# A change to a kernel

A Trainium2 kernel in Tile for eight cores. Each change is traced through the code before it is run; then its result is given, and at the end why.

## The inputs

From the reference program:

~~~python
kernel_name = 'mk_adj_preln_d2_adj_r2_da2dc6'
_drawn_inputs = setup_float32
def setup_float32(seed: int=0):
    np.random.seed(seed)
    _w = jnp.asarray
    def _rec_inputs():
        import jax
        import jax.numpy as jnp
        _gk = jax.random.key(0)
        x = -0.0002037 + 1 * jax.random.normal(jax.random.fold_in(_gk, 1), (5000, 128), jnp.float32)
        _a = jax.random.bernoulli(jax.random.fold_in(_gk, 2), 0.0004, (5000, 5000))
        _a = jnp.logical_or(_a, jnp.swapaxes(_a, -1, -2))
        _a = jnp.logical_or(_a, jnp.eye(5000, dtype=bool))
        _af = _a.astype(jnp.float32)
        adj = _af
        return (x, adj)
    x, adj = _rec_inputs()
    def _L0_gnn_setup():
        import jax, jax.numpy as jnp
        import numpy as np
        N = 5000
        F = 128
        C = 16
        AL = 0.1
        EPS = 1e-12
        key = jax.random.key(0)
        k1, k2, k3, k4 = jax.random.split(key, 4)
        A = (jax.random.uniform(k1, (N, N)) > 0.99).astype(jnp.float32)
        x = jax.random.normal(k2, (N, F), dtype=jnp.float32)
        h0 = jax.random.normal(k3, (N, F), dtype=jnp.float32)
        labels = jax.random.randint(k4, (N,), 0, C)
        y = jax.nn.one_hot(labels, C, dtype=jnp.float32)
        return {'input': x, 'A': A, 'h0': h0, 'y': y}
    _L0_gnn_all = _L0_gnn_setup()
    _L0_gnn_in = {k: v for k, v in _L0_gnn_all.items() if k in ('h0', 'y')}
    del _L0_gnn_all
    def _L1_gnn_setup():
        import jax, jax.numpy as jnp
        import numpy as np
        N = 5000
        NFEAT = 128
        NHID = 128
        key = jax.random.key(0)
        k1, k2, k3, k4 = jax.random.split(key, 4)
        x = jax.random.normal(k1, (N, NFEAT), dtype=jnp.float32)
        adj = jax.random.uniform(k2, (N, N), dtype=jnp.float32)
        stdv = 1.0 / np.sqrt(NHID)
        weight = jax.random.uniform(k3, (2 * NFEAT, NHID), dtype=jnp.float32, minval=-stdv, maxval=stdv)
        bias = jax.random.uniform(k4, (NHID,), dtype=jnp.float32, minval=-stdv, maxval=stdv)
        return {'x': x, 'adj': adj, 'weight': weight, 'bias': bias}
    _L1_gnn_all = _L1_gnn_setup()
    _L1_gnn_in = {k: v for k, v in _L1_gnn_all.items() if k in ('weight', 'bias')}
    del _L1_gnn_all
    return {'x': x, 'adj': adj, 'L0_gnn_h0': _L0_gnn_in['h0'], 'L0_gnn_y': _L0_gnn_in['y'], 'L1_gnn_weight': _L1_gnn_in['weight'], 'L1_gnn_bias': _L1_gnn_in['bias']}
def setup_float32(seed=0):
    import zlib
    import numpy as np
    out = dict(_drawn_inputs(seed))
    spreads = {}
    factors = {'L1_gnn_bias': 3.172}
    for name, (base, spread) in spreads.items():
        noise = np.random.default_rng([zlib.crc32(name.encode()), seed]).standard_normal(out[name].shape)
        drawn = base * np.exp(spread * noise) if base else spread * noise
        out[name] = jnp.asarray(drawn.astype(out[name].dtype))
    for name, factor in factors.items():
        out[name] = (out[name] * factor).astype(out[name].dtype)
    return out
def setup_inputs():
    return {k: jnp.asarray(v).astype(jnp.bfloat16) for k, v in setup_float32(0).items()}
~~~

## The kernel

This version passes the check below.

~~~python
from concourse import mybir, bass
from concourse.expressions import smin
from concourse.kernels.custom_comms.mesh import tile_mesh_allgather_device
BF = mybir.dt.bfloat16
F32 = mybir.dt.float32
ALU = mybir.AluOpType
ACTF = mybir.ActivationFunctionType
N = 5000
F = 128
P = 128
NB = 40
NC = 5
GROUPS = [list(range(8))]
TAIL0 = N - 640
def input_shard_spec():
    return {}
def kernel(tc, ins, outs):
    nc = tc.nc
    x, adj, h0, y = ins["x"], ins["adj"], ins["L0_gnn_h0"], ins["L0_gnn_y"]
    w, bias = ins["L1_gnn_weight"], ins["L1_gnn_bias"]
    out = outs[0]
    def row0(eng):
        pid = eng.partition_id()
        return eng.snap(smin(pid * 640, N - 640))
    rs = row0(nc.sync)
    ra = row0(nc.scalar)
    import contextlib
    with contextlib.ExitStack() as es:
        cp = es.enter_context(tc.sbuf_pool(name="const", bufs=1))
        wk = es.enter_context(tc.sbuf_pool(name="work", bufs=2))
        yyp = es.enter_context(tc.psum_pool(name="yyp", bufs=2))
        acp = es.enter_context(tc.psum_pool(name="acp", bufs=2))
        ident = cp.tile([P, P], BF, name="ident")
        cmat = cp.tile([P, P], BF, name="cmat")
        nc.gpsimd.memset(ident[:], 0.0)
        nc.gpsimd.affine_select(out=ident[:], in_=ident[:], compare_op=ALU.not_equal, fill=1.0,
                                base=0, pattern=[[-1, P]], channel_multiplier=1)
        nc.gpsimd.memset(cmat[:], -1.0 / F)
        nc.gpsimd.affine_select(out=cmat[:], in_=cmat[:], compare_op=ALU.not_equal, fill=1.0 - 1.0 / F,
                                base=0, pattern=[[-1, P]], channel_multiplier=1)
        invf = cp.tile([P, 1], BF, name="invf")
        nc.gpsimd.memset(invf[:], 1.0 / F)
        ones = cp.tile([P, 1], BF, name="ones")
        nc.gpsimd.memset(ones[:], 1.0)
        eps = cp.tile([P, 1], F32, name="eps")
        nc.gpsimd.memset(eps[:], 1e-5)
        ynat = cp.tile([P, NB, 16], BF, name="ynat")
        nc.scalar.dma_start(out=ynat[:, 0:35, :], in_=y[0:4480, :].rearrange("(b p) c -> p b c", p=P))
        nc.scalar.dma_start(out=ynat[:, 35:40, :], in_=y[TAIL0:N, :].rearrange("(b p) c -> p b c", p=P))
        yown = cp.tile([P, NC, 16], BF, name="yown")
        nc.scalar.dma_start(out=yown[:], in_=y[bass.ds(ra, 640), :].rearrange("(b p) c -> p b c", p=P))
        wsb = cp.tile([P, 2, F], BF, name="wsb")
        nc.scalar.dma_start(out=wsb[:], in_=w[:, :].rearrange("(k p) f -> p k f", p=P))
        bsb = cp.tile([1, F], BF, name="bsb")
        nc.scalar.dma_start(out=bsb[:], in_=bias[:].rearrange("(o f) -> o f", o=1))
        xo = cp.tile([P, NC, F], BF, name="xo")
        nc.scalar.dma_start(out=xo[:], in_=x[bass.ds(ra, 640), :].rearrange("(b p) c -> p b c", p=P))
        ho = cp.tile([P, NC, F], BF, name="ho")
        nc.scalar.dma_start(out=ho[:], in_=h0[bass.ds(ra, 640), :].rearrange("(b p) c -> p b c", p=P))
        xT = cp.tile([P, NB * P], BF, name="xT")
        AT = [cp.tile([P, NB, P], BF, name=f"AT{t}") for t in range(NC)]
        PIECES = [(0, 12), (12, 12), (24, 11), (35, 5)]
        def load_at(t, b0, nb):
            c0 = b0 * P if b0 < 35 else TAIL0
            nc.sync.dma_start_transpose(out=AT[t][:, b0:b0 + nb, :],
                                        in_=adj[bass.ds(rs + t * P, P), c0:c0 + nb * P])
        load_at(0, 0, 12)
        nc.sync.dma_start_transpose(out=xT[:, 0:2560].unsqueeze(1), in_=x[0:2560, :])
        load_at(0, 12, 12)
        nc.sync.dma_start_transpose(out=xT[:, 2560:4480].unsqueeze(1), in_=x[2560:4480, :])
        nc.sync.dma_start_transpose(out=xT[:, 4480:5120].unsqueeze(1), in_=x[TAIL0:N, :])
        load_at(0, 24, 11)
        load_at(0, 35, 5)
        for t in range(1, NC):
            for b0, nb in PIECES:
                load_at(t, b0, nb)
        for t in range(NC):
            nc.gpsimd.memset(AT[t][0:120, 35, :], 0.0)
        ypad = cp.tile([P, 16, 3, 32], BF, name="ypad")
        nc.vector.memset(ypad[:], 0.0)
        yopad = cp.tile([P, NC, 3, 32], BF, name="yopad")
        nc.vector.memset(yopad[:], 0.0)
        for m in range(3):
            nc.vector.tensor_copy(out=ypad[:, 4 * m:4 * m + 4, :, 0:16].rearrange("p r g c -> p g r c"),
                                  in_=ynat[:, 12 * m:12 * m + 12, :].rearrange("p (g r) c -> p g r c", g=3))
        nc.vector.tensor_copy(out=ypad[:, 12:16, 0, 0:16], in_=ynat[:, 36:40, :])
        for g in range(3):
            nc.vector.tensor_copy(out=yopad[:, :, g, 0:16], in_=yown[:])
        yT = cp.tile([96, 16, P], BF, name="yT")
        yoT = cp.tile([96, NC, P], BF, name="yoT")
        pt = acp.tile([96, 8, P], BF, name="pt", tag="acc")
        for t in range(NC):
            nc.tensor.transpose(pt[:, t, :], yopad[:, t, :, :].rearrange("p g c -> p (g c)"), ident[:])
        nc.vector.tensor_copy(out=yoT[:], in_=pt[:, 0:NC, :])
        for hh in range(2):
            pt = acp.tile([96, 8, P], BF, name="pt", tag="acc")
            for q in range(8):
                nc.tensor.transpose(pt[:, q, :], ypad[:, 8 * hh + q, :, :].rearrange("p g c -> p (g c)"), ident[:])
            nc.vector.tensor_copy(out=yT[:, 8 * hh:8 * hh + 8, :], in_=pt[:])
        onerow = cp.tile([1, P], BF, name="onerow")
        nc.gpsimd.memset(onerow[:], 1.0)
        bps = acp.tile([P, F], F32, name="bps", tag="acc")
        nc.tensor.matmul(bps[:], lhsT=onerow[:], rhs=bsb[:], start=True, stop=True)
        bfull = cp.tile([P, F], F32, name="bfull")
        nc.scalar.copy(out=bfull[:], in_=bps[:])
        sqT = cp.tile([P, NB * P], BF, name="sqT")
        for c0, c1 in ((0, 2560), (2560, 4480), (4480, 5120)):
            nc.gpsimd.tensor_tensor(out=sqT[:, c0:c1], in0=xT[:, c0:c1], in1=xT[:, c0:c1], op=ALU.mult)
        sps = acp.tile([P, 2, NB], F32, name="sps", tag="acc")
        for b in range(NB):
            nc.tensor.matmul(sps[:, 0, b:b + 1], lhsT=xT[:, b * P:(b + 1) * P], rhs=invf[:], start=True, stop=True)
        for b in range(NB):
            nc.tensor.matmul(sps[:, 1, b:b + 1], lhsT=sqT[:, b * P:(b + 1) * P], rhs=invf[:], start=True, stop=True)
        st = cp.tile([P, 2, NB], F32, name="st")
        nc.vector.tensor_copy(out=st[:], in_=sps[:])
        var = cp.tile([P, NB], F32, name="var")
        nc.vector.tensor_tensor(out=var[:], in0=st[:, 0, :], in1=st[:, 0, :], op=ALU.mult)
        nc.vector.tensor_tensor(out=var[:], in0=st[:, 1, :], in1=var[:], op=ALU.subtract)
        nc.vector.tensor_scalar(out=var[:], in0=var[:], scalar1=0.0, scalar2=None, op0=ALU.max)
        std = cp.tile([P, NB], F32, name="std")
        nc.scalar.activation(out=std[:], in_=var[:], func=ACTF.Sqrt, bias=eps[:])
        rstd = cp.tile([P, NB], F32, name="rstd")
        nc.vector.reciprocal(out=rstd[:], in_=std[:])
        hall = cp.tile([P, NB, F], BF, name="hall")
        uall = cp.tile([P, NB, F], BF, name="uall")
        for k in range(10):
            cps = acp.tile([P, 4, F], F32, name="cps", tag="acc")
            for r in range(4):
                b = 4 * k + r
                nc.tensor.matmul(cps[:, r, :], lhsT=xT[:, b * P:(b + 1) * P], rhs=cmat[:], start=True, stop=True)
            nc.scalar.activation(out=uall[:, 4 * k:4 * k + 4, :], in_=cps[:], func=ACTF.Relu)
            nc.gpsimd.tensor_tensor(out=hall[:, 4 * k:4 * k + 4, :], in0=uall[:, 4 * k:4 * k + 4, :],
                                    in1=rstd[:, 4 * k:4 * k + 4].unsqueeze(2).to_broadcast([P, 4, F]), op=ALU.mult)
        xb = cp.tile([P, NC, F], F32, name="xb")
        nc.vector.scalar_tensor_tensor(out=xb[:], in0=ho[:], scalar=0.1, in1=xo[:], op0=ALU.mult, op1=ALU.add)
        x1 = cp.tile([P, NC, F], F32, name="x1")
        z = cp.tile([P, NC, F], F32, name="z")
        gl = cp.tile([P, NC, F], BF, name="gl")
        for t in range(NC):
            W = wk.tile([P, NB, P], BF, name="W")
            WA = wk.tile([P, NB, P], BF, name="WA")
            for m in range(4):
                nb = 12 if m < 3 else 4
                b0 = 12 * m
                yy = yyp.tile([P, 12, P], F32, name="yy")
                for r in range(4):
                    for g in range(nb // 4):
                        nc.tensor.matmul(yy[:, 4 * g + r, :], lhsT=yT[32 * g:32 * g + 32, 4 * m + r, :],
                                         rhs=yoT[32 * g:32 * g + 32, t, :], start=True, stop=True)
                yb = wk.tile([P, 12, P], BF, name="yb", bufs=3)
                nc.scalar.copy(out=yb[:, 0:nb, :], in_=yy[:, 0:nb, :])
                nc.vector.tensor_tensor(out=W[:, b0:b0 + nb, :], in0=yb[:, 0:nb, :], in1=AT[t][:, b0:b0 + nb, :], op=ALU.mult)
                nc.vector.tensor_single_scalar(out=WA[:, b0:b0 + nb, :].bitcast(mybir.dt.uint16),
                                               in_=W[:, b0:b0 + nb, :].bitcast(mybir.dt.uint16),
                                               scalar=0x7FFF, op=ALU.bitwise_and)
            acc = acp.tile([P, F + 1], F32, name="acc", tag="acc")
            for b in range(NB):
                nc.tensor.matmul(acc[:, 0:F], lhsT=W[:, b, :], rhs=hall[:, b, :], start=(b == 0), stop=(b == NB - 1),
                                 skip_group_check=True)
                nc.tensor.matmul(acc[:, F:F + 1], lhsT=WA[:, b, :], rhs=ones[:], start=False, stop=(b == NB - 1),
                                 skip_group_check=True)
            l1 = wk.tile([P, 1], F32, name="l1")
            nc.vector.tensor_scalar(out=l1[:], in0=acc[:, F:F + 1], scalar1=1e-12, scalar2=1.0 / 0.9, op0=ALU.max, op1=ALU.mult)
            rl = wk.tile([P, 1], F32, name="rl")
            nc.vector.reciprocal(out=rl[:], in_=l1[:])
            nc.vector.scalar_tensor_tensor(out=x1[:, t, :], in0=acc[:, 0:F], scalar=rl[:], in1=xb[:, t, :],
                                           op0=ALU.mult, op1=ALU.add)
            bs = wk.tile([P, 6], F32, name="bs")
            nc.vector.bn_stats(out=bs[:], in_=x1[:, t, :])
            mv = wk.tile([P, 2], F32, name="mv")
            nc.vector.bn_aggr(out=mv[:], in_=bs[:])
            sd = wk.tile([P, 1], F32, name="sd")
            nc.scalar.activation(out=sd[:], in_=mv[:, 1:2], func=ACTF.Sqrt, bias=eps[:])
            rd = wk.tile([P, 1], F32, name="rd")
            nc.vector.reciprocal(out=rd[:], in_=sd[:])
            u = wk.tile([P, F], BF, name="u")
            nc.vector.tensor_scalar(out=u[:], in0=x1[:, t, :], scalar1=mv[:, 0:1], scalar2=0.0, op0=ALU.subtract, op1=ALU.max)
            ups = acp.tile([P, P], BF, name="ups", tag="acc")
            nc.tensor.transpose(ups[:], u[:], ident[:])
            uT = wk.tile([P, P], BF, name="uT")
            nc.scalar.copy(out=uT[:], in_=ups[:])
            gps = acp.tile([P, 2, F], F32, name="gps", tag="acc")
            nc.tensor.matmul(gps[:], lhsT=uT[:], rhs=wsb[:], start=True, stop=True)
            nc.vector.tensor_scalar(out=gl[:, t, :], in0=gps[:, 1, :], scalar1=rd[:], scalar2=None, op0=ALU.mult)
            nc.vector.scalar_tensor_tensor(out=z[:, t, :], in0=gps[:, 0, :], scalar=rd[:], in1=bfull[:],
                                           op0=ALU.mult, op1=ALU.add)
        gall = cp.tile([P, 8, NC * F], BF, name="gall")
        tile_mesh_allgather_device(tc, gall[:], gl[:].rearrange("p t f -> p (t f)"), "R p f -> S p R f", replica_groups=GROUPS)
        fin = cp.tile([P, NC, F], BF, name="fin")
        for t in range(NC):
            ac2 = acp.tile([P, F], F32, name="ac2", tag="acc")
            for c in range(8):
                for k in range(NC):
                    b = 5 * c + k
                    nc.tensor.matmul(ac2[:], lhsT=AT[t][:, b, :], rhs=gall[:, c, k * F:(k + 1) * F],
                                     start=(b == 0), stop=(b == NB - 1))
            s = wk.tile([P, F], F32, name="s")
            nc.vector.tensor_tensor(out=s[:], in0=ac2[:], in1=z[:, t, :], op=ALU.add)
            nc.vector.scalar_tensor_tensor(out=fin[:, t, :], in0=s[:], scalar=0.0, in1=x1[:, t, :], op0=ALU.max, op1=ALU.add)
        oall = cp.tile([P, 8, NC * F], BF, name="oall")
        tile_mesh_allgather_device(tc, oall[:], fin[:].rearrange("p t f -> p (t f)"), "R p f -> S p R f", replica_groups=GROUPS)
        nc.sync.dma_start(out=out[0:4480, :].rearrange("(b p) f -> p b f", p=P),
                          in_=oall[:, 0:7, :].rearrange("p c (t f) -> p (c t) f", f=F))
        nc.scalar.dma_start(out=out[4480:4488, :], in_=oall[120:128, 7, 0:F])
        nc.scalar.dma_start(out=out[4488:5000, :].rearrange("(b p) f -> p b f", p=P),
                            in_=oall[:, 7, F:NC * F].rearrange("p (t f) -> p t f", f=F))
~~~

## The check

Each version is built for the chip and then run in the instruction-level simulator with its race detector on. The run must end, and the outputs must be finite and agree with the reference within bounds. A version can fail by a data race, a semaphore race, a deadlock, NaN or inf, wrong values, a read of memory that it has not written, or a refusal by the build. The simulator fills memory that was never written with NaN and refuses most reads of bytes that still belong to an earlier tile. Tile gives a tile its slot at its first write; tiles of one tag take their slots in the order in which the code first writes them, while other ready work may be reordered; a deadlock over slots is found when the kernel is built.

## Change 1, to the kernel above

~~~diff
--- before.py
+++ after.py
@@ -1,8 +1,9 @@
+import contextlib
 from concourse import mybir, bass
 from concourse.expressions import smin
-from concourse.kernels.custom_comms.mesh import tile_mesh_allgather_device
 BF = mybir.dt.bfloat16
 F32 = mybir.dt.float32
+U16 = mybir.dt.uint16
 ALU = mybir.AluOpType
 ACTF = mybir.ActivationFunctionType
 N = 5000
@@ -11,7 +12,9 @@
 NB = 40
 NC = 5
 GROUPS = [list(range(8))]
-TAIL0 = N - 640
+LAST = N - P
+AHEAD = 6
+SKEW = 1
 def input_shard_spec():
     return {}
 def kernel(tc, ins, outs):
@@ -19,17 +22,20 @@
     x, adj, h0, y = ins["x"], ins["adj"], ins["L0_gnn_h0"], ins["L0_gnn_y"]
     w, bias = ins["L1_gnn_weight"], ins["L1_gnn_bias"]
     out = outs[0]
-    def row0(eng):
+    def rows(eng):
         pid = eng.partition_id()
-        return eng.snap(smin(pid * 640, N - 640))
-    rs = row0(nc.sync)
-    ra = row0(nc.scalar)
-    import contextlib
+        return eng.snap(pid * 640), eng.snap(smin(pid * 640 + 512, LAST))
+    rs, rs4 = rows(nc.sync)
+    ra, ra4 = rows(nc.scalar)
+    rv = nc.vector.snap(nc.vector.partition_id() * 640)
     with contextlib.ExitStack() as es:
         cp = es.enter_context(tc.sbuf_pool(name="const", bufs=1))
         wk = es.enter_context(tc.sbuf_pool(name="work", bufs=2))
-        yyp = es.enter_context(tc.psum_pool(name="yyp", bufs=2))
+        yyp = es.enter_context(tc.psum_pool(name="yyp", bufs=3))
         acp = es.enter_context(tc.psum_pool(name="acp", bufs=2))
+        yT = cp.tile([P, NB * P], BF, name="yT")
+        nc.vector.memset(yT[:, 0:2560], 0.0)
+        nc.gpsimd.memset(yT[:, 2560:5120], 0.0)
         ident = cp.tile([P, P], BF, name="ident")
         cmat = cp.tile([P, P], BF, name="cmat")
         nc.gpsimd.memset(ident[:], 0.0)
@@ -39,126 +45,139 @@
         nc.gpsimd.affine_select(out=cmat[:], in_=cmat[:], compare_op=ALU.not_equal, fill=1.0 - 1.0 / F,
                                 base=0, pattern=[[-1, P]], channel_multiplier=1)
         invf = cp.tile([P, 1], BF, name="invf")
-        nc.gpsimd.memset(invf[:], 1.0 / F)
-        ones = cp.tile([P, 1], BF, name="ones")
-        nc.gpsimd.memset(ones[:], 1.0)
-        eps = cp.tile([P, 1], F32, name="eps")
-        nc.gpsimd.memset(eps[:], 1e-5)
-        ynat = cp.tile([P, NB, 16], BF, name="ynat")
-        nc.scalar.dma_start(out=ynat[:, 0:35, :], in_=y[0:4480, :].rearrange("(b p) c -> p b c", p=P))
-        nc.scalar.dma_start(out=ynat[:, 35:40, :], in_=y[TAIL0:N, :].rearrange("(b p) c -> p b c", p=P))
-        yown = cp.tile([P, NC, 16], BF, name="yown")
-        nc.scalar.dma_start(out=yown[:], in_=y[bass.ds(ra, 640), :].rearrange("(b p) c -> p b c", p=P))
+        nc.vector.memset(invf[:], 1.0 / F)
+        ones = cp.tile([P, P], BF, name="ones")
+        nc.vector.memset(ones[:], 1.0)
+        bpad = cp.tile([P, F], BF, name="bpad")
+        nc.vector.memset(bpad[:], 0.0)
+        apad = cp.tile([P, NC, P], BF, name="apad")
+        nc.vector.memset(apad[:], 0.0)
+        xT = cp.tile([P, NB * P], BF, name="xT")
+        AT = [cp.tile([P, NB, P], BF, name=f"AT{t}") for t in range(NC)]
+        def arow(t):
+            if t == 4:
+                return adj[bass.ds(rs4, P), :]
+            q, e = divmod(t, 2)
+            return adj[bass.ds(rs + 256 * q, 256), :].rearrange("(p two) c -> two p c", two=2)[e]
+        def load_at(t, b0, nb):
+            nc.sync.dma_start_transpose(out=AT[t][:, b0:b0 + nb, :], in_=arow(t)[:, b0 * P:(b0 + nb) * P])
+        nc.sync.dma_start_transpose(out=xT[:, 0:3072].unsqueeze(1), in_=x[0:3072, :])
+        nc.sync.dma_start_transpose(out=yT[0:16, 0:4992].unsqueeze(1), in_=y[0:4992, :])
+        nc.sync.dma_start_transpose(out=xT[:, 3072:4992].unsqueeze(1), in_=x[3072:4992, :])
+        load_at(0, 0, 16)
+        load_at(0, 16, 23)
+        load_at(1, 0, 39)
+        load_at(2, 0, 39)
+        load_at(3, 0, 39)
+        load_at(4, 0, 24)
+        load_at(4, 24, 15)
+        xy39 = cp.tile([P, F + 16], BF, name="xy39")
+        nc.scalar.dma_start(out=xy39[:, F:F + 16], in_=y[LAST:N, :])
+        nc.scalar.dma_start(out=xy39[:, 0:F], in_=x[LAST:N, :])
+        for q in range(2):
+            nc.scalar.dma_start(out=apad[:, 2 * q:2 * q + 2, 120:128],
+                                in_=adj[bass.ds(ra + 256 * q, 256), 4992:5000].rearrange("(p two) c -> p two c", two=2))
+        nc.scalar.dma_start(out=apad[:, 4, 120:128], in_=adj[bass.ds(ra4, P), 4992:5000])
+        def load_own(dst, src):
+            for q in range(2):
+                nc.scalar.dma_start(out=dst[:, 2 * q:2 * q + 2, :],
+                                    in_=src[bass.ds(ra + 256 * q, 256), :].rearrange("(p two) f -> p two f", two=2))
+            nc.scalar.dma_start(out=dst[:, 4, :], in_=src[bass.ds(ra4, P), :])
+        xo = cp.tile([P, NC, F], BF, name="xo")
+        load_own(xo, x)
+        ho = cp.tile([P, NC, F], BF, name="ho")
+        load_own(ho, h0)
         wsb = cp.tile([P, 2, F], BF, name="wsb")
         nc.scalar.dma_start(out=wsb[:], in_=w[:, :].rearrange("(k p) f -> p k f", p=P))
-        bsb = cp.tile([1, F], BF, name="bsb")
-        nc.scalar.dma_start(out=bsb[:], in_=bias[:].rearrange("(o f) -> o f", o=1))
-        xo = cp.tile([P, NC, F], BF, name="xo")
-        nc.scalar.dma_start(out=xo[:], in_=x[bass.ds(ra, 640), :].rearrange("(b p) c -> p b c", p=P))
-        ho = cp.tile([P, NC, F], BF, name="ho")
-        nc.scalar.dma_start(out=ho[:], in_=h0[bass.ds(ra, 640), :].rearrange("(b p) c -> p b c", p=P))
-        xT = cp.tile([P, NB * P], BF, name="xT")
-        AT = [cp.tile([P, NB, P], BF, name=f"AT{t}") for t in range(NC)]
-        PIECES = [(0, 12), (12, 12), (24, 11), (35, 5)]
-        def load_at(t, b0, nb):
-            c0 = b0 * P if b0 < 35 else TAIL0
-            nc.sync.dma_start_transpose(out=AT[t][:, b0:b0 + nb, :],
-                                        in_=adj[bass.ds(rs + t * P, P), c0:c0 + nb * P])
-        load_at(0, 0, 12)
-        nc.sync.dma_start_transpose(out=xT[:, 0:2560].unsqueeze(1), in_=x[0:2560, :])
-        load_at(0, 12, 12)
-        nc.sync.dma_start_transpose(out=xT[:, 2560:4480].unsqueeze(1), in_=x[2560:4480, :])
-        nc.sync.dma_start_transpose(out=xT[:, 4480:5120].unsqueeze(1), in_=x[TAIL0:N, :])
-        load_at(0, 24, 11)
-        load_at(0, 35, 5)
-        for t in range(1, NC):
-            for b0, nb in PIECES:
-                load_at(t, b0, nb)
+        nc.scalar.dma_start(out=bpad[0:1, :], in_=bias[:].rearrange("(o f) -> o f", o=1))
+        pt = acp.tile([P, 2, P], BF, name="pt", tag="acc")
+        nc.tensor.transpose(pt[:, 0, :], xy39[:, 0:F], ident[:])
+        nc.tensor.transpose(pt[0:16, 1, :], xy39[:, F:F + 16], ident[:])
+        nc.vector.tensor_copy(out=xT[:, 4992:5120], in_=pt[:, 0, :])
+        nc.vector.tensor_copy(out=yT[0:16, 4992:5120], in_=pt[0:16, 1, :])
+        pa = acp.tile([P, NC, P], BF, name="pa", tag="acc")
         for t in range(NC):
-            nc.gpsimd.memset(AT[t][0:120, 35, :], 0.0)
-        ypad = cp.tile([P, 16, 3, 32], BF, name="ypad")
-        nc.vector.memset(ypad[:], 0.0)
-        yopad = cp.tile([P, NC, 3, 32], BF, name="yopad")
-        nc.vector.memset(yopad[:], 0.0)
-        for m in range(3):
-            nc.vector.tensor_copy(out=ypad[:, 4 * m:4 * m + 4, :, 0:16].rearrange("p r g c -> p g r c"),
-                                  in_=ynat[:, 12 * m:12 * m + 12, :].rearrange("p (g r) c -> p g r c", g=3))
-        nc.vector.tensor_copy(out=ypad[:, 12:16, 0, 0:16], in_=ynat[:, 36:40, :])
-        for g in range(3):
-            nc.vector.tensor_copy(out=yopad[:, :, g, 0:16], in_=yown[:])
-        yT = cp.tile([96, 16, P], BF, name="yT")
-        yoT = cp.tile([96, NC, P], BF, name="yoT")
-        pt = acp.tile([96, 8, P], BF, name="pt", tag="acc")
+            nc.tensor.transpose(pa[:, t, :], apad[:, t, :], ident[:])
         for t in range(NC):
-            nc.tensor.transpose(pt[:, t, :], yopad[:, t, :, :].rearrange("p g c -> p (g c)"), ident[:])
-        nc.vector.tensor_copy(out=yoT[:], in_=pt[:, 0:NC, :])
-        for hh in range(2):
-            pt = acp.tile([96, 8, P], BF, name="pt", tag="acc")
-            for q in range(8):
-                nc.tensor.transpose(pt[:, q, :], ypad[:, 8 * hh + q, :, :].rearrange("p g c -> p (g c)"), ident[:])
-            nc.vector.tensor_copy(out=yT[:, 8 * hh:8 * hh + 8, :], in_=pt[:])
-        onerow = cp.tile([1, P], BF, name="onerow")
-        nc.gpsimd.memset(onerow[:], 1.0)
-        bps = acp.tile([P, F], F32, name="bps", tag="acc")
-        nc.tensor.matmul(bps[:], lhsT=onerow[:], rhs=bsb[:], start=True, stop=True)
-        bfull = cp.tile([P, F], F32, name="bfull")
-        nc.scalar.copy(out=bfull[:], in_=bps[:])
+            nc.vector.tensor_copy(out=AT[t][:, 39, :], in_=pa[:, t, :])
+        yo = cp.tile([P, NC, P], BF, name="yo")
+        nc.vector.tensor_copy(out=yo[:, 0:4, :].rearrange("k (q t) p -> k q t p", q=2),
+                              in_=yT[:, bass.ds(rv, 512)].rearrange("k (q p t) -> k q t p", q=2, t=2))
+        nc.vector.tensor_copy(out=yo[:, 4, :], in_=yT[:, bass.ds(rv + 512, P)])
+        ybs = {}
+        def emit_yy(s):
+            t, k = divmod(s, 5)
+            yy = yyp.tile([P, 8, P], F32, name="yy", tag="yy")
+            for r in range(8):
+                nc.tensor.matmul(yy[:, r, :], lhsT=yT[:, (8 * k + r) * P:(8 * k + r + 1) * P], rhs=yo[:, t, :],
+                                 start=True, stop=True)
+            yb = wk.tile([P, 8, P], BF, name="yb", bufs=AHEAD + 2)
+            nc.scalar.copy(out=yb[:], in_=yy[:])
+            ybs[s] = yb
         sqT = cp.tile([P, NB * P], BF, name="sqT")
-        for c0, c1 in ((0, 2560), (2560, 4480), (4480, 5120)):
-            nc.gpsimd.tensor_tensor(out=sqT[:, c0:c1], in0=xT[:, c0:c1], in1=xT[:, c0:c1], op=ALU.mult)
-        sps = acp.tile([P, 2, NB], F32, name="sps", tag="acc")
-        for b in range(NB):
-            nc.tensor.matmul(sps[:, 0, b:b + 1], lhsT=xT[:, b * P:(b + 1) * P], rhs=invf[:], start=True, stop=True)
-        for b in range(NB):
-            nc.tensor.matmul(sps[:, 1, b:b + 1], lhsT=sqT[:, b * P:(b + 1) * P], rhs=invf[:], start=True, stop=True)
-        st = cp.tile([P, 2, NB], F32, name="st")
-        nc.vector.tensor_copy(out=st[:], in_=sps[:])
-        var = cp.tile([P, NB], F32, name="var")
-        nc.vector.tensor_tensor(out=var[:], in0=st[:, 0, :], in1=st[:, 0, :], op=ALU.mult)
-        nc.vector.tensor_tensor(out=var[:], in0=st[:, 1, :], in1=var[:], op=ALU.subtract)
-        nc.vector.tensor_scalar(out=var[:], in0=var[:], scalar1=0.0, scalar2=None, op0=ALU.max)
-        std = cp.tile([P, NB], F32, name="std")
-        nc.scalar.activation(out=std[:], in_=var[:], func=ACTF.Sqrt, bias=eps[:])
-        rstd = cp.tile([P, NB], F32, name="rstd")
-        nc.vector.reciprocal(out=rstd[:], in_=std[:])
+        uall = cp.tile([P, NB, F], BF, name="uall")
         hall = cp.tile([P, NB, F], BF, name="hall")
-        uall = cp.tile([P, NB, F], BF, name="uall")
-        for k in range(10):
-            cps = acp.tile([P, 4, F], F32, name="cps", tag="acc")
-            for r in range(4):
-                b = 4 * k + r
-                nc.tensor.matmul(cps[:, r, :], lhsT=xT[:, b * P:(b + 1) * P], rhs=cmat[:], start=True, stop=True)
-            nc.scalar.activation(out=uall[:, 4 * k:4 * k + 4, :], in_=cps[:], func=ACTF.Relu)
-            nc.gpsimd.tensor_tensor(out=hall[:, 4 * k:4 * k + 4, :], in0=uall[:, 4 * k:4 * k + 4, :],
-                                    in1=rstd[:, 4 * k:4 * k + 4].unsqueeze(2).to_broadcast([P, 4, F]), op=ALU.mult)
+        def emit_ln(b0, b1):
+            n = b1 - b0
+            nc.vector.tensor_tensor(out=sqT[:, b0 * P:b1 * P], in0=xT[:, b0 * P:b1 * P], in1=xT[:, b0 * P:b1 * P],
+                                    op=ALU.mult)
+            sps = acp.tile([P, 2, NB], F32, name="sps", tag="acc")
+            for i, src in enumerate((xT, sqT)):
+                for b in range(b0, b1):
+                    nc.tensor.matmul(sps[:, i, b - b0:b - b0 + 1], lhsT=src[:, b * P:(b + 1) * P], rhs=invf[:],
+                                     start=True, stop=True)
+            st = wk.tile([P, NB], F32, name="st")
+            nc.vector.tensor_copy(out=st[:, 0:n], in_=sps[:, 0, 0:n])
+            var = wk.tile([P, NB], F32, name="var")
+            nc.vector.tensor_tensor(out=var[:, 0:n], in0=st[:, 0:n], in1=st[:, 0:n], op=ALU.mult)
+            nc.vector.tensor_tensor(out=var[:, 0:n], in0=sps[:, 1, 0:n], in1=var[:, 0:n], op=ALU.subtract)
+            nc.vector.tensor_scalar(out=var[:, 0:n], in0=var[:, 0:n], scalar1=0.0, scalar2=1e-5, op0=ALU.max, op1=ALU.add)
+            rstd = wk.tile([P, NB], F32, name="rstd")
+            nc.gpsimd.tensor_scalar(out=rstd[:, 0:n], in0=var[:, 0:n], scalar1=-0.5, scalar2=None, op0=ALU.pow)
+            for k in range(b0, b1, 8):
+                cps = yyp.tile([P, 8, F], F32, name="cps", tag="yy")
+                for r in range(8):
+                    nc.tensor.matmul(cps[:, r, :], lhsT=xT[:, (k + r) * P:(k + r + 1) * P], rhs=cmat[:],
+                                     start=True, stop=True)
+                nc.scalar.activation(out=uall[:, k:k + 8, :], in_=cps[:], func=ACTF.Relu)
+                nc.gpsimd.tensor_tensor(out=hall[:, k:k + 8, :], in0=uall[:, k:k + 8, :],
+                                        in1=rstd[:, k - b0:k - b0 + 8].unsqueeze(2).to_broadcast([P, 8, F]), op=ALU.mult)
+        for s in range(2):
+            emit_yy(s)
+        emit_ln(0, 24)
+        for s in range(2, 4):
+            emit_yy(s)
+        emit_ln(24, 40)
+        for s in range(4, AHEAD):
+            emit_yy(s)
         xb = cp.tile([P, NC, F], F32, name="xb")
-        nc.vector.scalar_tensor_tensor(out=xb[:], in0=ho[:], scalar=0.1, in1=xo[:], op0=ALU.mult, op1=ALU.add)
         x1 = cp.tile([P, NC, F], F32, name="x1")
-        z = cp.tile([P, NC, F], F32, name="z")
-        gl = cp.tile([P, NC, F], BF, name="gl")
-        for t in range(NC):
-            W = wk.tile([P, NB, P], BF, name="W")
-            WA = wk.tile([P, NB, P], BF, name="WA")
-            for m in range(4):
-                nb = 12 if m < 3 else 4
-                b0 = 12 * m
-                yy = yyp.tile([P, 12, P], F32, name="yy")
-                for r in range(4):
-                    for g in range(nb // 4):
-                        nc.tensor.matmul(yy[:, 4 * g + r, :], lhsT=yT[32 * g:32 * g + 32, 4 * m + r, :],
-                                         rhs=yoT[32 * g:32 * g + 32, t, :], start=True, stop=True)
-                yb = wk.tile([P, 12, P], BF, name="yb", bufs=3)
-                nc.scalar.copy(out=yb[:, 0:nb, :], in_=yy[:, 0:nb, :])
-                nc.vector.tensor_tensor(out=W[:, b0:b0 + nb, :], in0=yb[:, 0:nb, :], in1=AT[t][:, b0:b0 + nb, :], op=ALU.mult)
-                nc.vector.tensor_single_scalar(out=WA[:, b0:b0 + nb, :].bitcast(mybir.dt.uint16),
-                                               in_=W[:, b0:b0 + nb, :].bitcast(mybir.dt.uint16),
-                                               scalar=0x7FFF, op=ALU.bitwise_and)
-            acc = acp.tile([P, F + 1], F32, name="acc", tag="acc")
-            for b in range(NB):
-                nc.tensor.matmul(acc[:, 0:F], lhsT=W[:, b, :], rhs=hall[:, b, :], start=(b == 0), stop=(b == NB - 1),
+        uTA = [cp.tile([P, 2 * P], BF, name=f"uT{q}") for q in range(2)]
+        uTB = cp.tile([P, P], BF, name="uTB")
+        gA = cp.tile([P, 4, F], BF, name="gA")
+        gB = cp.tile([P, F], BF, name="gB")
+        accs = {}
+        def emit_mult(s):
+            t, k = divmod(s, 5)
+            W = wk.tile([P, 8, P], BF, name="W", bufs=4)
+            WA = wk.tile([P, 8, P], BF, name="WA", bufs=4)
+            yb = ybs.pop(s)
+            nc.vector.tensor_tensor(out=W[:], in0=yb[:], in1=AT[t][:, 8 * k:8 * k + 8, :], op=ALU.mult)
+            nc.vector.tensor_single_scalar(out=WA[:].bitcast(U16), in_=W[:].bitcast(U16), scalar=0x7FFF, op=ALU.bitwise_and)
+            return W, WA
+        def emit_wh(s, W, WA):
+            t, k = divmod(s, 5)
+            if k == 0:
+                accs[t] = acp.tile([P, 512], F32, name="acc", tag="acc")
+            acc = accs[t]
+            for r in range(8):
+                b = 8 * k + r
+                nc.tensor.matmul(acc[:, 0:F], lhsT=W[:, r, :], rhs=hall[:, b, :], start=(b == 0), stop=(b == NB - 1),
                                  skip_group_check=True)
-                nc.tensor.matmul(acc[:, F:F + 1], lhsT=WA[:, b, :], rhs=ones[:], start=False, stop=(b == NB - 1),
+                nc.tensor.matmul(acc[:, F:F + 1], lhsT=WA[:, r, :], rhs=ones[:, 0:1], start=False, stop=(b == NB - 1),
                                  skip_group_check=True)
+        def emit_x1(t):
+            acc = accs[t]
             l1 = wk.tile([P, 1], F32, name="l1")
             nc.vector.tensor_scalar(out=l1[:], in0=acc[:, F:F + 1], scalar1=1e-12, scalar2=1.0 / 0.9, op0=ALU.max, op1=ALU.mult)
             rl = wk.tile([P, 1], F32, name="rl")
@@ -169,38 +188,113 @@
             nc.vector.bn_stats(out=bs[:], in_=x1[:, t, :])
             mv = wk.tile([P, 2], F32, name="mv")
             nc.vector.bn_aggr(out=mv[:], in_=bs[:])
-            sd = wk.tile([P, 1], F32, name="sd")
-            nc.scalar.activation(out=sd[:], in_=mv[:, 1:2], func=ACTF.Sqrt, bias=eps[:])
             rd = wk.tile([P, 1], F32, name="rd")
-            nc.vector.reciprocal(out=rd[:], in_=sd[:])
+            nc.gpsimd.tensor_scalar(out=rd[:], in0=mv[:, 1:2], scalar1=1e-5, scalar2=-0.5, op0=ALU.add, op1=ALU.pow)
             u = wk.tile([P, F], BF, name="u")
-            nc.vector.tensor_scalar(out=u[:], in0=x1[:, t, :], scalar1=mv[:, 0:1], scalar2=0.0, op0=ALU.subtract, op1=ALU.max)
-            ups = acp.tile([P, P], BF, name="ups", tag="acc")
-            nc.tensor.transpose(ups[:], u[:], ident[:])
-            uT = wk.tile([P, P], BF, name="uT")
-            nc.scalar.copy(out=uT[:], in_=ups[:])
-            gps = acp.tile([P, 2, F], F32, name="gps", tag="acc")
-            nc.tensor.matmul(gps[:], lhsT=uT[:], rhs=wsb[:], start=True, stop=True)
-            nc.vector.tensor_scalar(out=gl[:, t, :], in0=gps[:, 1, :], scalar1=rd[:], scalar2=None, op0=ALU.mult)
-            nc.vector.scalar_tensor_tensor(out=z[:, t, :], in0=gps[:, 0, :], scalar=rd[:], in1=bfull[:],
-                                           op0=ALU.mult, op1=ALU.add)
-        gall = cp.tile([P, 8, NC * F], BF, name="gall")
-        tile_mesh_allgather_device(tc, gall[:], gl[:].rearrange("p t f -> p (t f)"), "R p f -> S p R f", replica_groups=GROUPS)
-        fin = cp.tile([P, NC, F], BF, name="fin")
-        for t in range(NC):
-            ac2 = acp.tile([P, F], F32, name="ac2", tag="acc")
-            for c in range(8):
-                for k in range(NC):
-                    b = 5 * c + k
-                    nc.tensor.matmul(ac2[:], lhsT=AT[t][:, b, :], rhs=gall[:, c, k * F:(k + 1) * F],
-                                     start=(b == 0), stop=(b == NB - 1))
-            s = wk.tile([P, F], F32, name="s")
-            nc.vector.tensor_tensor(out=s[:], in0=ac2[:], in1=z[:, t, :], op=ALU.add)
-            nc.vector.scalar_tensor_tensor(out=fin[:, t, :], in0=s[:], scalar=0.0, in1=x1[:, t, :], op0=ALU.max, op1=ALU.add)
-        oall = cp.tile([P, 8, NC * F], BF, name="oall")
-        tile_mesh_allgather_device(tc, oall[:], fin[:].rearrange("p t f -> p (t f)"), "R p f -> S p R f", replica_groups=GROUPS)
-        nc.sync.dma_start(out=out[0:4480, :].rearrange("(b p) f -> p b f", p=P),
-                          in_=oall[:, 0:7, :].rearrange("p c (t f) -> p (c t) f", f=F))
-        nc.scalar.dma_start(out=out[4480:4488, :], in_=oall[120:128, 7, 0:F])
-        nc.scalar.dma_start(out=out[4488:5000, :].rearrange("(b p) f -> p b f", p=P),
-                            in_=oall[:, 7, F:NC * F].rearrange("p (t f) -> p t f", f=F))
+            nc.vector.tensor_scalar(out=u[:], in0=x1[:, t, :], scalar1=mv[:, 0:1], scalar2=rd[:], op0=ALU.subtract, op1=ALU.mult)
+            return u
+        def emit_uT(t, u):
+            ups = accs[t][:, 192:256].bitcast(BF)
+            nc.tensor.transpose(ups, u[:], ident[:])
+            if t < 4:
+                q, e = divmod(t, 2)
+                dst = uTA[q][:].rearrange("k (p two) -> k two p", two=2)[:, e, :]
+            else:
+                dst = uTB[:]
+            nc.scalar.activation(out=dst, in_=ups, func=ACTF.Relu)
+        def emit_g(t):
+            gps = accs[t][:, 256:512]
+            if t == 4:
+                nc.tensor.matmul(gps[:, 0:F], lhsT=uTB[:], rhs=wsb[:, 1, :], start=True, stop=True)
+                nc.vector.tensor_copy(out=gB[:], in_=gps[:, 0:F])
+            else:
+                q = t // 2
+                for e in range(2):
+                    nc.tensor.matmul(gps[:, e * F:(e + 1) * F], lhsT=uTA[q][:, e * P:(e + 1) * P], rhs=wsb[:, 1, :],
+                                     start=True, stop=True)
+                nc.scalar.copy(out=gA[:, 2 * q:2 * q + 2, :].rearrange("p e f -> p (e f)"), in_=gps)
+        nst = 5 * NC
+        pend = {}
+        us = {}
+        for s in range(nst + SKEW):
+            if s + AHEAD < nst:
+                emit_yy(s + AHEAD)
+            if s < nst:
+                pend[s] = emit_mult(s)
+            d = s - SKEW
+            if d >= 0:
+                emit_wh(d, *pend.pop(d))
+                t, k = divmod(d, 5)
+                if k == 2 and t == 0:
+                    nc.vector.scalar_tensor_tensor(out=xb[:], in0=ho[:], scalar=0.1, in1=xo[:], op0=ALU.mult, op1=ALU.add)
+                if k == 4:
+                    us[t] = emit_x1(t)
+                if k == 1 and t > 0:
+                    emit_uT(t - 1, us.pop(t - 1))
+                if k == 2 and t in (2, 4):
+                    emit_g(t - 1)
+        gallA = cp.tile([P, 8, 4 * F], BF, name="gallA")
+        gallB = cp.tile([P, 8, F], BF, name="gallB")
+        fin = [cp.tile([P, 2, F], BF, name=f"fin{q}") for q in range(3)]
+        oall = [cp.tile([P, 8, 2 * F], BF, name=f"oall{q}") for q in range(2)] + [cp.tile([P, 8, F], BF, name="oall2")]
+        shared = [gallA[:], gallB[:], oall[0][:], oall[1][:], oall[2][:]]
+        PAT = "R p f -> S p R f"
+        with tc.collective(replica_groups=GROUPS, shared_outs=shared, sems=5) as cc:
+            sem = cc.sems
+            cc.remote_dma_broadcast_einops(gallA[:], gA[:].rearrange("p t f -> p (t f)"), remote_sem=sem[0], repeat=PAT)
+            emit_uT(4, us.pop(4))
+            emit_g(4)
+            cc.remote_dma_broadcast_einops(gallB[:], gB[:], remote_sem=sem[1], repeat=PAT)
+            cc.wait_inc(sem[0], 16, acquire=[gallA[:]])
+            cc.wait_inc(sem[1], 16, acquire=[gallB[:]])
+            ac2 = [yyp.tile([P, 2, 512], F32, name="ac2", tag="yy") for _ in range(3)]
+            def a2(t):
+                q, e = divmod(t, 2)
+                return ac2[q][:, e, 0:F]
+            for t in range(NC):
+                nc.tensor.matmul(a2(t), lhsT=ones[:], rhs=bpad[:], start=True, stop=False)
+                if t < 4:
+                    q, e = divmod(t, 2)
+                    us_ = uTA[q][:].rearrange("k (p two) -> k two p", two=2)[:, e, :]
+                else:
+                    us_ = uTB[:]
+                nc.tensor.matmul(a2(t), lhsT=us_, rhs=wsb[:, 0, :], start=False, stop=False)
+            def bulk(t):
+                for c in range(8):
+                    for k in range(4):
+                        nc.tensor.matmul(a2(t), lhsT=AT[t][:, 5 * c + k, :], rhs=gallA[:, c, k * F:(k + 1) * F],
+                                         start=False, stop=False)
+            def rest(t):
+                for c in range(8):
+                    nc.tensor.matmul(a2(t), lhsT=AT[t][:, 5 * c + 4, :], rhs=gallB[:, c, :], start=False, stop=(c == 7))
+            def finish(t):
+                q, e = divmod(t, 2)
+                nc.vector.scalar_tensor_tensor(out=fin[q][:, e, :], in0=a2(t), scalar=0.0, in1=x1[:, t, :],
+                                               op0=ALU.max, op1=ALU.add)
+            def send(q):
+                src = fin[q][:].rearrange("p e f -> p (e f)") if q < 2 else fin[2][:, 0, :]
+                cc.remote_dma_broadcast_einops(oall[q][:], src, remote_sem=sem[2 + q], repeat=PAT)
+            bulk(0)
+            bulk(1)
+            rest(0)
+            finish(0)
+            rest(1)
+            finish(1)
+            send(0)
+            for t in range(2, NC):
+                bulk(t)
+                rest(t)
+                finish(t)
+                if t == 3:
+                    send(1)
+            send(2)
+            for q in range(3):
+                cc.wait_inc(sem[2 + q], 16, acquire=[oall[q][:]])
+        for q in range(2):
+            o = out[0:5120 - 640, :].rearrange("(c r) f -> r c f", r=640)
+            nc.sync.dma_start(out=o[256 * q:256 * q + 256].rearrange("(p two) c f -> p c two f", two=2),
+                              in_=oall[q][:, 0:7, :].rearrange("p c (two f) -> p c two f", two=2))
+            nc.scalar.dma_start(out=out[4480 + 256 * q:4736 + 256 * q, :].rearrange("(p two) f -> p two f", two=2),
+                                in_=oall[q][:, 7, :].rearrange("p (two f) -> p two f", two=2))
+        nc.sync.dma_start(out=o[512:640].rearrange("p c f -> p c f"), in_=oall[2][:, 0:7, :])
+        nc.scalar.dma_start(out=out[4992:5000, :], in_=oall[2][120:128, 7, :])
~~~

### Trace

1. Hunks in order.
- Header: `U16`, `LAST = 4872`, `AHEAD = 6`, `SKEW = 1`; the mesh helper import goes.
- Row registers: `rs`, `rs4`, `ra`, `ra4`, and `rv` on the vector engine.
- Pools: `yyp` goes to 3 buffers. `yT` becomes [128, 5120] with memsets by two engines.
- Loads: new transposes of x, y and adj, side tiles `xy39` and `apad`, and paired rows through `load_own`.
- `pt`, `pa` and `yo` replace the padded y path.
- `emit_yy` and `emit_ln` share the tag "yy"; `pow` replaces Sqrt and reciprocal.
- `emit_mult`, `emit_wh`, `emit_x1`, `emit_uT` and `emit_g` run in a skewed loop; `acc` is [128, 512] and also holds `ups` and `gps`.
- One `tc.collective` has five semaphores, three `ac2` tiles and three sends; the output stores are new.

2. Are the dynamic rows in bounds? For core 7, `rs` = 4480, and the last pair starts at 4480+256 = 4736 and ends at 4992. `rs4` = min(4992, 4872) = 4872, ending at 5000. For core 6, `rs4` = 4352. `yT[:, bass.ds(rv + 512, P)]` ends at 4480+640 = 5120, the tile's width. All fit for eight cores.

3. Do the tail blocks have a writer? `xT` gets 0:3072 and 3072:4992 by DMA and 4992:5120 from `pt[:, 0, :]`. `yT[0:16]` gets 0:4992 by DMA and the last 128 from `pt[0:16, 1, :]`. Rows 16..127 come from the two memsets, which cover 0:2560 and 2560:5120. `AT[t]` gets blocks 0..38 by transpose (t=0: 16+23; t=4: 24+15) and block 39 from `pa`. `apad` is zeroed, then columns 120:128 get adj columns 4992:5000. The transpose puts those in partitions 120..127, where x rows 4992..4999 lie in the block starting at 4872. Duplicate rows meet zeros, so nothing is counted twice.

4. Is the y transpose legal? `yT[0:16, 0:4992].unsqueeze(1)` takes `y[0:4992, :]`, 2-byte data, 16 destination partitions, 4992 rows, both multiples of 16. The Trainium skill's DMA page asks for a 2-byte type, SBUF destination and a partition dimension that is a multiple of 16, and says that small inputs may go through a rearranged pattern. Such a pattern over 16 engines would be about 4992 elements each, below 65,535. The builder's code for this narrow input is left out, so a residual doubt remains. The adj sources for t<4 step two rows but keep each row contiguous.

5. Do rows agree under the pairing? For t<4, partition p of tile t=2q+e is row 256q+2p+e in `arow`, `load_own` and `apad`. `yo` reads `"k (q p t) -> k q t p"`, the same row. `emit_uT` writes `"k (p two) -> k two p"`[e], so `uTA[q]` column 2p+e is row 256q+2p+e in natural order. `emit_g` takes `e*P:(e+1)*P`, hence `gA[:, 2q+e]` is natural block 2q+e, which matches `AT[t][:, 5c+k]` against `gallA[:, c, k*F...]`. The self term reads the strided `us_`, giving paired rows again, as `x1` and `ac2` use. For c=7, k=4, `gallB[:, 7]` holds rows 4872..4999 and AT block 39 has zeros above partition 120. The maps close.

6. PSUM space and slots. "yy" tiles are 8×128×4 = 4096 bytes, two banks, three buffers: six banks. "acc" takes two. Eight in total, exactly the memory. "acc" order is pt, pa, sps, sps, acc0..acc4. acc2's first write at d=(2,0) needs acc0 free; its last use is `emit_uT(0)` at (1,1). acc3 at (3,0) needs acc1, last used by `emit_g(1)` at (2,2). acc4 at (4,0) needs acc2, last used by `emit_uT(2)` at (3,1). "yy" order is yy0, yy1, three cps, yy2, yy3, two cps, then yy4 onward, each drained by ACT. The three `ac2` tiles follow yy24. No cycle appears.

7. SBUF rotation. At s, live `yb` run s..s+6, seven of eight buffers. W and WA have two pairs live of four. At the first trip s=0, yy6 and mult(0) are emitted; at s=1, wh(0). At s=18, yy24; at s=25, wh(24) and `emit_x1(4)`. `us[4]` is popped inside the collective. The six 10 KiB constants and the 51,200 bytes of `AT` leave ample room below 208 KiB.

8. Does sharing an acc bank damage a sum? `start=(b == 0)` clears the bank's bits; the WA column then overwrites first and adds later. The PSUM page says a transpose clears the whole bank's bits, not data. `ups` is columns 192:256, 128 bf16 after the bitcast, aligned pairs. It depends on `u`, which depends on `x1`, so both acc reads are finished. `gps` at 256:512 likewise starts later, and its two products do not accumulate. Nothing adds into that bank afterward.

9. `ac2` groups. `a2(t)` is `[:, e, 0:F]` with 512 fp32 per e, one bank each, so five groups sit in five banks. The bias matmul starts each one: ones times `bpad`, whose only nonzero row is the bias. The self, bulk and rest matmuls use start=False, and c=7 stops. DVE in `finish(0)` reads another bank than `bulk(2)` writes. Bank order for same-bank accesses comes from Tile.

10. Arithmetic and operands. `rstd` = (max(var,0)+1e-5)^-0.5 on GpSimd from SBUF; `rd` also. GpSimd touches no PSUM. The two-input var subtraction has one PSUM operand. `u` is scaled by positive `rd` before Relu, equal to scaling after, and the later matmul includes w's first half and bias. The Trainium skill does not say whether GpSimd takes `pow`; no printed line refuses it.

11. Collective. All cores issue sends A then B, then wait sem0 and sem1, then sends 0..2 with waits on sems 2..4. Each semaphore has one broadcast round and one wait of 16, so a later round cannot satisfy an earlier wait. No wait precedes the sends that it needs. `gallA`, `gallB` and `oall` are distinct constant tiles, listed in `shared`. How many counts a sender adds is in omitted code. The transposes precede the sends, and Tile keeps the two apart locally.

12. Output. q=0,1 and the last 128-row piece cover rows 0..511 and 512..639 of seven cores; core 7 adds 4480:4736, 4736:4992 and 4992:5000 from partitions 120:128. Every row is stored once after the three waits.

13. Weighing: no certain fault is found. The riskiest new access is the reuse of the acc bank for `ups` and `gps`, closed by the dependency through `u` and the `accs` slot order. Remaining doubt lies in the narrow y transpose and the collective's counts. The forecast is a pass.

Verdict before the run: it passes the check (chance of passing: 74 in 100).

### Result

The version was refused by the build.

~~~text
AssertionError: tensor_scalar on nc.gpsimd: op0=pow and op1=bypass must each be one of bypass, add, subtract, mult, max, min, is_equal, is_gt, is_ge, is_le, is_lt, the Pool engine's TENSOR_SCALAR op set (neuron-cc: NCC_IXCG966 "Instruction engine check failed (Pool)"; a bit-vector op pair is a Vector-engine-only form there, NCC_IBIR766). not_equal and the bit-vector ops run on nc.vector.tensor_scalar; divide, pow, mod and abs_max on neither engine's tensor_scalar
~~~

## Trying a fix

The message refuses `tensor_scalar` on `nc.gpsimd` because `op0=pow` is outside the Pool engine's op set, and adds that `pow` runs on neither engine's `tensor_scalar`. Step 10 left this open as a doubt and did not find it. The named pair, `op0=pow` with `op1=bypass`, fits the `rstd` line in `emit_ln`, which passes `scalar2=None`; `emit_ln(0, 24)` reaches it first. The `rd` line in `emit_x1` repeats the slip with `op0=ALU.add, op1=ALU.pow`, and would be refused later. Moving either line to the vector engine would not help. A repair has to supply (variance + 1e-5)^-0.5 from accepted operations. The kernel before the change did so with a ScalarE `Sqrt`, bias `eps`, and a VectorE `reciprocal`, so both places take that pair and the `eps` tile returns.

~~~diff
--- before.py
+++ after.py
@@ -47,4 +47,6 @@
         invf = cp.tile([P, 1], BF, name="invf")
         nc.vector.memset(invf[:], 1.0 / F)
+        eps = cp.tile([P, 1], F32, name="eps")
+        nc.vector.memset(eps[:], 1e-5)
         ones = cp.tile([P, P], BF, name="ones")
         nc.vector.memset(ones[:], 1.0)
@@ -132,7 +134,9 @@
             nc.vector.tensor_tensor(out=var[:, 0:n], in0=st[:, 0:n], in1=st[:, 0:n], op=ALU.mult)
             nc.vector.tensor_tensor(out=var[:, 0:n], in0=sps[:, 1, 0:n], in1=var[:, 0:n], op=ALU.subtract)
-            nc.vector.tensor_scalar(out=var[:, 0:n], in0=var[:, 0:n], scalar1=0.0, scalar2=1e-5, op0=ALU.max, op1=ALU.add)
+            nc.vector.tensor_scalar(out=var[:, 0:n], in0=var[:, 0:n], scalar1=0.0, scalar2=None, op0=ALU.max)
+            std = wk.tile([P, NB], F32, name="std")
+            nc.scalar.activation(out=std[:, 0:n], in_=var[:, 0:n], func=ACTF.Sqrt, bias=eps[:])
             rstd = wk.tile([P, NB], F32, name="rstd")
-            nc.gpsimd.tensor_scalar(out=rstd[:, 0:n], in0=var[:, 0:n], scalar1=-0.5, scalar2=None, op0=ALU.pow)
+            nc.vector.reciprocal(out=rstd[:, 0:n], in_=std[:, 0:n])
             for k in range(b0, b1, 8):
                 cps = yyp.tile([P, 8, F], F32, name="cps", tag="yy")
@@ -189,6 +193,8 @@
             mv = wk.tile([P, 2], F32, name="mv")
             nc.vector.bn_aggr(out=mv[:], in_=bs[:])
+            sd = wk.tile([P, 1], F32, name="sd")
+            nc.scalar.activation(out=sd[:], in_=mv[:, 1:2], func=ACTF.Sqrt, bias=eps[:])
             rd = wk.tile([P, 1], F32, name="rd")
-            nc.gpsimd.tensor_scalar(out=rd[:], in0=mv[:, 1:2], scalar1=1e-5, scalar2=-0.5, op0=ALU.add, op1=ALU.pow)
+            nc.vector.reciprocal(out=rd[:], in_=sd[:])
             u = wk.tile([P, F], BF, name="u")
             nc.vector.tensor_scalar(out=u[:], in0=x1[:, t, :], scalar1=mv[:, 0:1], scalar2=rd[:], op0=ALU.subtract, op1=ALU.mult)
~~~

No `pow` is left, and both replacement operations stood in the passing kernel with the same operand types. The values stay (variance + 1e-5)^-0.5, with `eps` added once. The new tiles `eps`, `std` and `sd` take only a few hundred bytes per partition, and no PSUM slot is added. The larger risk is a fault behind the refusal: the bitcast `ups` view, the compute inside the collective, and its counts were not yet built or run. These weigh less than the evidence for a pass. Chance of passing: 72 in 100.

The patched version passed the check.

The run confirms that the check accepts a `Sqrt` followed by `reciprocal` at both places, and it shows no second fault; the patched version was not run on a chip. The patch cures the fault for the check. It gives up one part of the change, the inverse square root on GpSimd, and keeps the rest. No run tested the `rstd` and `rd` hunks apart. The build stopped at `op0=pow` with `op1=bypass`, but the message requires both operations to be in the list, so its rule covers the `rd` line's `op1=ALU.pow` too.

## Why change 1 failed

The rule comes from the build's message: each operation of a Pool `tensor_scalar` must be bypass, add, subtract, mult, max, min or one of five comparisons. An operation outside that list is refused whatever its operands and values. Before the change these values came from a `Sqrt` activation on the scalar engine and a VectorE `reciprocal`, so no `tensor_scalar` carried a power.

On a chip. The build refuses this version, so no program exists and nothing reaches a chip.

The trace in hindsight. Step 10 reached the exact place but settled the doubt on an absence: "no printed line refuses it". It verified the arithmetic and that no PSUM operand reached GpSimd, but not the operation itself.

The printed code gave a warning. The passing kernel's GpSimd work was memset, affine_select and `tensor_tensor` with mult, so the power was a new operation there with nothing shown to support it. That called for suspicion; the exact list is a builder rule that the message states. Step 13 did not carry this doubt and ranked the shared acc bank as riskiest; the patched version passed with that bank reuse unchanged.

Step 11 gives the order of sends and waits as the code has it, but that order alone does not show what waits: `cc.wait_inc` only declares that a count will come and by default holds no engine; later accesses of the acquired buffers wait. Its open count is settled: each of eight senders adds 2, giving 16. Two counts are wrong without bearing on the result. Step 7 names six 10 KiB constants besides `AT`, but there are five (`yT`, `xT`, `sqT`, `uall`, `hall`). Step 1 gives the collective three sends, but it issues five broadcasts: `gallA`, `gallB` and three for `oall`. Step 5 places the zeros of AT block 39 above partition 120, but they fill partitions 0 to 119, as step 3 implies; this does not bear on the result either.

To carry over. For every `tensor_scalar` placed on the Pool engine, check both `op0` and `op1` against that engine's operation set, in which pow is absent. By the message, the Vector engine's `tensor_scalar` does not take pow either.
